# A change to a kernel

A Trainium2 kernel in raw Bass for eight cores. Each change is traced through the code before it is run; then its result is given, and at the end why.

## The inputs

The reference program's inputs, by name, type and shape, before any split over the cores:

~~~text
x: float32 [2, 2048, 512]
ctx_1024: float32 [2, 77, 512]
mask_BxS2_if1: int32 [2, 77]
L0_attn_W_q: float32 [512, 512]
L0_attn_W_k: float32 [512, 512]
L0_attn_W_v: float32 [512, 512]
L0_xattn_Wq: float32 [512, 512]
L0_xattn_Wk: float32 [512, 512]
L0_xattn_Wv: float32 [512, 512]
L0_xattn_Wo: float32 [512, 512]
L0_ffn_w1: float32 [2048, 512]
L0_ffn_b1: float32 [2048]
L0_ffn_w2: float32 [512, 2048]
L0_ffn_b2: float32 [512]
L1_attn_W_q: float32 [512, 512]
L1_attn_W_k: float32 [512, 512]
L1_attn_W_v: float32 [512, 512]
L1_attn_W_o: float32 [512, 512]
L1_attn_beta_param: float32 [16]
L1_xattn_w_sim: float32 [1536]
L1_xattn_b_sim: float32 [1]
L1_xattn_W_qv: float32 [2048, 512]
L1_xattn_b_qv: float32 [512]
L1_ffn_ln_scale: float32 [512]
L1_ffn_ln_bias: float32 [512]
L1_ffn_attn_w: float32 [512, 512]
L1_ffn_attn_b: float32 [512]
L1_ffn_gate_w: float32 [8, 512]
L1_ffn_w1: float32 [8, 512, 2048]
L1_ffn_b1: float32 [8, 2048]
L1_ffn_w2: float32 [8, 2048, 512]
L1_ffn_b2: float32 [8, 512]
L1_ffn_next_w: float32 [512, 512]
L1_ffn_next_b: float32 [512]
~~~

## The kernel

This version passes the check below. Parts that the changes do not touch are left out, as marked.

~~~python
from contextlib import ExitStack
import concourse.bass as bass
from concourse import mybir
F32 = mybir.dt.float32
BF16 = mybir.dt.bfloat16
I32 = mybir.dt.int32
ALU = mybir.AluOpType
ACT = mybir.ActivationFunctionType
AX_X = mybir.AxisListType.X
P = 128
B = 2
CORES = 8
PARTS = CORES // B
S = 2048
D = 512
DC = D // P
TB = S // P
OWN = TB // PARTS
LN_EPS = 1e-5
K = 77
H = 16
DK = D // H
HC = P // DK
# ... lines 24 to 30 left out
def run_stages(eng, stages, n=TB):
    for i in range(n + max(lag for lag, _ in stages)):
        for lag, stage in stages:
            if 0 <= i - lag < n:
                stage(i - lag, (i - lag) % 2)
# ... lines 36 to 63 left out
def l0_attention(nc, d, x, own, store, q_hat, gf, x0, ffn, ffn_raw, ffn_in, ident, ones, minus_half, consts):
    with ExitStack() as ctx:
# ... lines 66 to 92 left out
        ps = ph.banks()
        psT, psG = ps[:, 0], ps[:, 7]
# ... lines 95 to 141 left out
        def _(pool):
# ... lines 143 to 149 left out
            def layernorm_scale(t, p):
                reached(pool, mv_ready, t)
                freed(pool, rstd_ready, t)
                carry_wait(nc, pool, consts)
                nc.gpsimd.tensor_scalar(var_eps[:, p:p + 1], mv[:, p, 1:2], LN_EPS, None, ALU.add).then_inc(var_ready, 1)
                reached(pool, var_ready, t)
                nc.gpsimd.tensor_tensor(rstd[:, p:p + 1], var_eps[:, p:p + 1], minus_half[:, 0:1],
                                        ALU.pow).then_inc(rstd_ready, 1)
# ... lines 158 to 173 left out
        def _(dve):
            def normalise(t, p):
                dve.wait_ge(x_in[p], t // 2 * 16 + 16)
                nc.vector.bn_stats(stats[:, p, :], x[:, t]).then_inc(stats_done, 1)
                reached(dve, stats_done, t)
                carry_wait(nc, dve, consts)
                nc.vector.bn_aggr(mv[:, p, :], stats[:, p, :]).then_inc(mv_ready, 1)
                reached(dve, rstd_ready, t)
                freed(dve, xnT_psum, t)
                nc.vector.tensor_scalar(xn[:, p, :], x[:, t], mv[:, p, 0:1], rstd[:, p:p + 1],
                                        ALU.subtract, ALU.mult).then_inc(xn_ready, 1)
# ... lines 185 to 301 left out
        self.bias = ph.sb("bias", [P, 2, K], BF16)
# ... lines 303 to 313 left out
def l0_cross_attention(nc, d, x, q_hat, gf, x0, ffn, ident, identb, ones, minus_half, eps, consts):
    with ExitStack() as ctx:
# ... lines 316 to 327 left out
        ntop = ph.sb("ntop", [P, 2, H])
# ... lines 329 to 335 left out
        mean = ph.sb("mean", [P, 2])
# ... lines 337 to 342 left out
        ps = ph.banks()
        psT, psQ, psV, psY = ps[:, 0], ps[:, 1], ps[:, 6], ps[:, 7]
        psS = lambda j: ps[:, 2 + j % 2, 0:HC * K].rearrange("t (n k) -> t n k", n=HC)
        psW = psY[:, 0:2]
        psP = lambda g: ps[0:K, 4 + g % 2]
# ... lines 348 to 366 left out
        def _(pool):
# ... lines 368 to 370 left out
            def layernorm_scale(t, p):
                reached(pool, mv_ready, t)
                freed(pool, xn_ready, t)
                nc.gpsimd.tensor_tensor(var_eps[:, p:p + 1], mv[:, p, 1:2], eps[:], ALU.add).then_inc(var_ready, 1)
                reached(pool, var_ready, t)
                nc.gpsimd.tensor_tensor(rstd[:, p:p + 1], var_eps[:, p:p + 1], minus_half[:, 0:1],
                                        ALU.pow).then_inc(rstd_ready, 1)
# ... lines 378 to 388 left out
        def _(dve):
            def statistics(t, p):
                reached(dve, moved_ready, t)
                nc.vector.tensor_tensor(x[:, t], x[:, t], moved[:, p], ALU.add).then_inc(x_moved, 1)
                reached(dve, x_moved, t)
                carry_wait(nc, dve, consts)
                nc.vector.bn_stats(stats[:, p, :], x[:, t]).then_inc(stats_done, 1)
                reached(dve, stats_done, t)
                freed(dve, xn_ready, t)
                carry_wait(nc, dve, consts)
                nc.vector.bn_aggr(mv[:, p, :], stats[:, p, :]).then_inc(mv_ready, 1)
            def normalise(t, p):
                reached(dve, rstd_ready, t)
                freed(dve, xnT_psum, t)
                nc.vector.tensor_scalar(xn[:, p, :], x[:, t], mv[:, p, 0:1], rstd[:, p:p + 1],
                                        ALU.subtract, ALU.mult).then_inc(xn_ready, 1)
# ... lines 405 to 409 left out
            def tops(chunks):
                def stage(t, p):
                    for j in chunks:
                        reached(dve, scores, t, j + 1, DC)
                        freed(dve, exp_ready, t, j + 1, DC)
                        nc.vector.tensor_reduce(ntop[:, p, j * HC:(j + 1) * HC], psS(j), AX_X, ALU.max,
                                                negate=True).then_inc(top_ready, 1)
# ... lines 417 to 468 left out
            def peak(t, p):
                reached(dve, new_xn_ready, t)
                nc.vector.tensor_reduce(bound[:, p, 0:1], new_xn[:], AX_X, ALU.max,
                                        apply_absolute_value=True).then_inc(peak_ready, 1)
# ... lines 473 to 494 left out
        def _(act):
# ... lines 496 to 511 left out
            def high_xn(t, p):
                reached(act, xnT_psum, t)
                freed(act, qT_psum, t)
                nc.scalar.copy(xh[:, p].rearrange(flat), psT).then_inc(xh_ready, 1)
            def keep_pT(chunks):
                def stage(t, p):
                    for g in chunks:
# ... lines 519 to 523 left out
                        nc.scalar.copy(pT[:, g % 2].rearrange("k n t -> k (n t)"), psP(g)).then_inc(pT_ready, 1)
# ... lines 525 to 536 left out
            def integers(t, p):
                reached(act, rounded, t)
                nc.scalar.activation(ffn.early[:, t], new_xn[:], ACT.Copy, bias=-ROUND).then_inc(integers_ready, 1)
# ... lines 540 to 542 left out
        def _(pe):
# ... lines 544 to 558 left out
            def queries(t, p):
# ... lines 560 to 608 left out
            def weight_sum(t, p):
                if t == MEAN_AT:
                    pe.wait_ge(sum_ready, 1)
                    pe.wait_ge(x_added, MEAN_AT - 4)
                    nc.tensor.matmul(psW, ones[:], sum1[:], start=True, stop=True).then_inc(sum_psum, 1)
# ... lines 614 to 633 left out
def l0_ffn(nc, d, x, ffn, inf, attn_in, ident, identb, ones, minus_half, eps, consts):
    with ExitStack() as ctx:
# ... lines 636 to 639 left out
        ps = ph.banks()
# ... lines 641 to 656 left out
        psT = ps[:, 0, 0:D // 2].bitcast(BF16)
        psH = lambda n: ps[:, 1 + n]
# ... lines 659 to 733 left out
        def _(dve):
            def statistics(t, p):
                nc.vector.bn_stats(stats[:, p, :], x[:, t + EARLY]).then_inc(stats_done, 1)
# ... lines 737 to 741 left out
            def normalise(t, p):
                reached(dve, rs_own, t, 2, 6)
                freed(dve, qx_ready, t)
                nc.vector.tensor_scalar(xn[:, p, :], x[:, t + EARLY], mv[:, p, 0:1], rs[:, p, 1:2],
                                        ALU.subtract, ALU.mult).then_inc(xn_ready, 1)
            def top_x(t, p):
                reached(dve, xn_ready, t)
                freed(dve, ax_own, t, 1, 2)
                nc.vector.tensor_reduce(ax[:, p, 0:1], xn[:, p, :], AX_X, ALU.max,
                                        apply_absolute_value=True).then_inc(top_ready, 1)
# ... lines 752 to 757 left out
            def quantise(t, p):
                reached(dve, ax_own, t, 1, 2)
                nc.vector.reciprocal(ax[:, p, 2:3], ax[:, p, 1:2]).then_inc(ax_own, 1)
# ... lines 761 to 767 left out
            def bias(t, p):
# ... lines 769 to 787 left out
            def inverse_h(t, p):
                reached(dve, ah_own, t, 1, 2)
                nc.vector.reciprocal(ah[:, p, 2:3], ah[:, p, 1:2]).then_inc(ah_own, 1)
# ... lines 791 to 807 left out
        def _(act):
            def keep_qxT(t, p):
                reached(act, qxT_psum, t)
                freed(act, h_psum, t, 4, 4)
                nc.scalar.copy(qxT[:, p].rearrange("p c t -> p (c t)"), psT).then_inc(qxT_ready, 1)
# ... lines 813 to 820 left out
            def integers_of_x(t, p):
# ... lines 822 to 824 left out
                nc.scalar.activation(qx[:, p], xn[:, p], ACT.Copy, bias=-ROUND).then_inc(qx_ready, 1)
# ... lines 826 to 830 left out
            def scale_h(t, p):
                reached(act, kh_ready, t)
                nc.scalar.activation(hid[:, p], hid[:, p], ACT.Copy, scale=ah[:, p, 3:4], bias=ROUND).then_inc(h_rounded, 1)
# ... lines 834 to 893 left out
        self.norm = ph.sb("norm", [P, 2, DC])
        self.attn_bias = ph.sb("attn_bias", [P, DC])
# ... lines 896 to 899 left out
        self.ntop = ph.sb("ntop", [P, TB])
        self.parts = ph.sb("parts", [3 * 32, K], BF16)
        self.first_rows = ph.sb("first_rows", [3 * 32, P], BF16)
# ... lines 903 to 906 left out
        self.inner_bias = ph.sb("inner_bias", [P, DC])
        self.w2h, self.w2l = (ffn.first[:, n].rearrange("p (c n) -> p c n", c=DC) for n in range(2))
        self.raw_w, self.raw_inner = (inf.room(u).rearrange("p (c n) -> p c n", c=DC) for u in (6, 7))
# ... lines 910 to 915 left out
def l1_attention(nc, d, x, own, inf, late, ident, identb, ones, minus_half, eps, consts):
    with ExitStack() as ctx:
# ... lines 918 to 922 left out
        expo, relu = (inf.room(1)[:, n * 2 * D:(n + 1) * 2 * D].rearrange("p (w c s t) -> p w c s t", w=2, c=DC, s=2)
# ... lines 924 to 954 left out
        ps = ph.banks()
# ... lines 956 to 962 stand in the diff
        names = ("stats_done mv_ready rs_ready one_made mask_made xn_ready xnT_psum xh_ready xl_ready q_psum q_expo q_relu "
                 "q_read k_psum k_expo k_relu k_read v_psum v_ready sq_ready sk_ready skT_psum sk_kept readout "
                 "den_ready rden_ready beta_ready vprev_ready vd_ready fm_ready u_psum m_ready scores "
                 "top_ready shifted e_ready pair_ready inv_ready invr_ready pT_psum pT_ready pv mixed_ready "
                 "a_ready aT_psum ah_ready al_ready y_psum x_added beta_made picked_ready chosen").split()
        (stats_done, mv_ready, rs_ready, one_made, mask_made, xn_ready, xnT_psum, xh_ready, xl_ready, q_psum, q_expo, q_relu,
         q_read, k_psum, k_expo, k_relu, k_read, v_psum, v_ready, sq_ready, sk_ready, skT_psum, sk_kept, readout,
         den_ready, rden_ready, beta_ready, vprev_ready, vd_ready, fm_ready, u_psum, m_ready, scores,
         top_ready, shifted, e_ready, pair_ready, inv_ready, invr_ready, pT_psum, pT_ready, pv, mixed_ready,
# ... lines 972 to 985 left out
        def once(stage):
            return lambda t, p: stage() if t == 0 else None
        def finish(stage):
            return lambda t, p: stage() if t == TB - 1 else None
        def each(stage):
            return lambda t, p: stage(t) if t < DC else None
        @block.sync
        def _(sp):
# ... lines 994 to 996 left out
            sp.dma_start(late.norm[:], d["ln"]).then_inc(late.small_in, 16)
            sp.dma_start(late.attn_bias[:], d["b_f1a"]).then_inc(late.small_in, 16)
            sp.dma_start(late.raw_w, d["w_x1_2"]).then_inc(late.w2_in, 16)
            sp.dma_start(late.raw_inner, d["w_f1a"]).then_inc(late.inner_in, 16)
# ... lines 1001 to 1003 left out
        def _(pool):
# ... lines 1005 to 1011 left out
            def layernorm_scale(t, p):
                reached(pool, mv_ready, t)
                freed(pool, xn_ready, t)
                steps = [(rs[:, p, 0:1], mv[:, p, 1:2], eps[:], ALU.add),
                         (rs[:, p, 1:2], rs[:, p, 0:1], minus_half[:, 0:1], ALU.pow),
                         (rs[:, p, 2:3], mv[:, p, 0:1], rs[:, p, 1:2], ALU.mult),
                         (rs[:, p, 3:4], rs[:, p, 2:3], minus_one[:], ALU.mult)]
                for n, (to, a, b, op) in enumerate(steps):
                    if n:
                        reached(pool, rs_ready, t, n, 4)
                    nc.gpsimd.tensor_tensor(to, a, b, op).then_inc(rs_ready, 1)
# ... lines 1023 to 1053 left out
        def _(dve):
# ... lines 1055 to 1061 left out
            def common_row():
                crow, parts = late.crow, late.parts
                middle, last = slice(32, 64), slice(64, 96)
                nc.vector.memset(late.first_rows[:], 0.0).then_inc(late.rows_zero, 1)
                dve.wait_ge(late.rows_zero, 1)
                for n in range(3):
                    nc.vector.memset(late.first_rows[32 * n:32 * n + 1], 1.0).then_inc(late.rows_made, 1)
                dve.wait_ge(late.crow_psum, 1)
                nc.vector.tensor_scalar(crow[:], psRow, late.bsim[:], None, ALU.add).then_inc(late.crow_ready, 1)
                dve.wait_ge(late.crow_ready, 1)
                nc.vector.tensor_copy(parts[:], crow[0:96]).then_inc(late.crow_part, 1)
                dve.wait_ge(late.crow_part, 1)
                nc.vector.tensor_tensor(crow[middle], crow[middle], parts[middle], ALU.subtract).then_inc(late.crow_part, 1)
                nc.vector.tensor_tensor(crow[last], crow[last], parts[last], ALU.subtract).then_inc(late.crow_part, 1)
                dve.wait_ge(late.crow_part, 3)
                nc.vector.tensor_copy(parts[middle], crow[middle]).then_inc(late.crow_part, 1)
                nc.vector.tensor_copy(parts[last], crow[last]).then_inc(late.crow_part, 1)
                dve.wait_ge(late.crow_part, 5)
# ... lines 1080 to 1088 stand in the diff
                reached(dve, new_stats_done, t)
                freed(dve, new_rs_ready, t, 3, 4)
# ... lines 1091 to 1098 left out
            def sim_tops(t, p):
                reached(dve, sim_psum, t)
                nc.vector.tensor_reduce(late.ntop[:, t:t + 1], psSim, AX_X, ALU.max, negate=True).then_inc(sim_top, 1)
            def low_inner(c):
# ... lines 1103 to 1106 left out
            def statistics(t, p):
                nc.vector.bn_stats(stats[:, p, :], x[:, t]).then_inc(stats_done, 1)
                reached(dve, stats_done, t)
                freed(dve, rs_ready, t, 3, 4)
                carry_wait(nc, dve, consts)
                nc.vector.bn_aggr(mv[:, p, :], stats[:, p, :]).then_inc(mv_ready, 1)
# ... lines 1113 to 1135 left out
            def read_memory(s):
                def stage(t, p):
# ... lines 1138 to 1140 left out
                    nc.vector.tensor_scalar(flat_den, psM[:, :, :, DK], 1e-6, None, ALU.add).then_inc(den_ready, 1)
                    reached(dve, den_ready, t, s + 1, 2)
                    nc.vector.reciprocal(rden[:, s], den[:, s]).then_inc(rden_ready, 1)
# ... lines 1144 to 1158 left out
            def remember(s):
                def stage(t, p):
                    reached(dve, u_psum, t, s + 1, 2)
                    for g in range(HC):
                        r = slice(g * DK, (g + 1) * DK)
                        block = memory[r].rearrange("p c (g n) -> p c g n", g=HC)[:, :, g]
                        nc.vector.tensor_tensor(block, psM[r, :, g], block, ALU.add).then_inc(m_ready, 1)
                return stage
            def shift(t, p):
# ... lines 1168 to 1170 left out
                nc.vector.tensor_reduce(top[:, p], masked, AX_X, ALU.max).then_inc(top_ready, 1)
# ... lines 1172 to 1175 left out
            def combine(t, p):
                reached(dve, pv, t)
                nc.vector.reciprocal(inv[:, p].rearrange("p (r c n) -> p r c n", r=2, c=DC),
                                     psP[:, :, :, :, DK]).then_inc(inv_ready, 1)
# ... lines 1180 to 1189 left out
            def choose_last():
                k = OWN - 1
# ... lines 1192 to 1197 left out
                nc.vector.tensor_tensor(x[:, t], psB, x[:, t], ALU.add).then_inc(x_added, 1)
            run_stages(dve, [(4, shift), (3, read_memory(0)), (5, low_a), (6, finish(choose_last)), (6, new_statistics),
# ... lines 1200 to 1206 stand in the diff
            halves = "p (c s t) -> p c s t"
            def normalise(t, p):
                reached(act, rs_ready, t, 4, 4)
                freed(act, xnT_psum, t)
                nc.scalar.activation(xn[:, p, :], x[:, t], ACT.Identity, scale=rs[:, p, 1:2],
                                     bias=rs[:, p, 3:4]).then_inc(xn_ready, 1)
            def high_xn(t, p):
                reached(act, xnT_psum, t)
                freed(act, v_psum, t)
                nc.scalar.copy(xh[:, p].rearrange(flat), psT).then_inc(xh_ready, 1)
            def high_a(t, p):
                reached(act, aT_psum, t)
                freed(act, y_psum, t)
                nc.scalar.copy(ah[:, p].rearrange(flat), psT).then_inc(ah_ready, 1)
            def new_normalise(t, p):
                reached(act, new_rs_ready, t, 4, 4)
                reached(act, chosen, t)
                nc.scalar.activation(x[:, t], x[:, t], ACT.Identity, scale=new_rs[:, p, 1:2],
                                     bias=new_rs[:, p, 3:4]).then_inc(new_ready, 1)
# ... lines 1226 to 1229 left out
            def keep_sk(t, p):
                reached(act, skT_psum, t)
                freed(act, u_psum, t, 2, 2)
                nc.scalar.copy(sk[:, p], psT).then_inc(sk_kept, 1)
            def keep_pT(t, p):
                for g in range(2):
                    reached(act, pT_psum, t, g + 1, 2)
                    nc.scalar.copy(pT[:, g].rearrange(flat), psS[:, g * 512:(g + 1) * 512]).then_inc(pT_ready, 1)
            def keep_q(t, p):
# ... lines 1239 to 1241 left out
                nc.scalar.activation(expo[:, 0], view, ACT.Exp).then_inc(q_expo, 1)
# ... lines 1243 to 1245 left out
            def keep_k(t, p):
# ... lines 1247 to 1249 left out
                nc.scalar.activation(expo[:, 1], view, ACT.Exp).then_inc(k_expo, 1)
# ... lines 1251 to 1264 left out
            def exponentials(t, p):
                reached(act, shifted, t)
                nc.scalar.activation(score[:, p], score[:, p], ACT.Exp).then_inc(e_ready, 1)
# ... lines 1268 to 1270 left out
            def high_inner(c):
                act.wait_ge(late.inner_in, 16)
                nc.scalar.activation(late.inner_h[:, c], late.raw_inner[:, c], ACT.Copy,
                                     scale=late.norm[:, 0, c:c + 1]).then_inc(late.inner_high, 1)
# ... lines 1275 to 1280 left out
            nc.scalar.activation(rest[:].rearrange("p (r c n) -> p r c n", r=2, c=DC),
                                 beta[:].rearrange("p (c r n) -> p r c n", r=2, c=DC), ACT.Copy, scale=-1.0, bias=1.0).then_inc(beta_made, 1)
# ... lines 1283 to 1286 left out
        def _(pe):
            def turn_a(t, p):
# ... lines 1289 to 1294 left out
            def turn_xn(t, p):
                reached(pe, xn_ready, t)
                freed(pe, al_ready, t, back=4)
                freed(pe, sk_kept, t, back=2)
                freed(pe, xl_ready, t, back=1)
                for c in range(DC):
                    mm = nc.tensor.transpose(psT[:, c * P:(c + 1) * P], xn[:, p, c * P:(c + 1) * P], ident[:])
                mm.then_inc(xnT_psum, 1)
            def turn_sk(t, p):
                reached(pe, sk_ready, t)
                freed(pe, xl_ready, t, back=-1)
                freed(pe, al_ready, t, back=3)
                freed(pe, sk_kept, t, back=1)
                for c in range(DC):
                    mm = nc.tensor.transpose(psT[:, c * P:(c + 1) * P], skq[:, p, c, 1:3], ident[:])
                mm.then_inc(skT_psum, 1)
# ... lines 1311 to 1317 stand in the diff
                mm.then_inc(newT_psum, 1)
            def similarity(t, p):
# ... lines 1320 to 1324 left out
                nc.tensor.matmul(psSim, late.first_rows[:], late.parts[:], start=True, stop=False)
                for n, (s, w) in enumerate([(new_h, late.gh), (new_l, late.gh), (new_h, late.gl)]):
                    for c in range(DC):
                        mm = nc.tensor.matmul(psSim, s[:, p, c], w[:, c], start=False, stop=n == 2 and c == DC - 1)
                mm.then_inc(sim_psum, 1)
            def common_row():
                pe.wait_ge(late.wide_ready, DC)
# ... lines 1332 to 1345 stand in the diff
                    if s == 0:
                        freed(pe, m_ready, t, 2 * HC, 2 * HC, back=1)
                    else:
                        reached(pe, m_ready, t, HC, 2 * HC)
                    for c in range(DC):
                        mm = nc.tensor.matmul(psM[:, c].rearrange("p g n -> p (g n)"),
                                              skq[:, p, c, 2 * s:2 * s + 2], memory[:, c], start=True, stop=True)
                    mm.then_inc(readout, 1)
                return stage
            def sum_update(s):
                def stage(t, p):
                    r = rows[s]
                    reached(pe, sk_kept, t)
                    reached(pe, vd_ready, t, s + 1, 2)
                    reached(pe, fm_ready, t, s + 1, 2)
                    for h in range(H):
                        c, g = divmod(h, HC)
                        mm = nc.tensor.matmul(psM[g * DK:(g + 1) * DK, c, g], sk[r, p, h * DK:(h + 1) * DK],
                                              vd[r, p, h], start=True, stop=True)
                    mm.then_inc(u_psum, 1)
                return stage
# ... lines 1367 to 1382 left out
            def queries(t, p):
# ... lines 1384 to 1411 left out
            def turn_probs(t, p):
                reached(pe, e_ready, t)
                pairs = score[:, p].rearrange("t (j n) k -> t j (n k)", n=2)
                for g in range(2):
                    for n in range(4):
                        mm = nc.tensor.transpose(psS[:, (4 * g + n) * P:(4 * g + n + 1) * P], pairs[:, 4 * g + n], ident[:])
                    mm.then_inc(pT_psum, 1)
            def attend(t, p):
                reached(pe, pair_ready, t, 4, 4)
                for g in range(2):
                    reached(pe, pT_ready, t, g + 1, 2)
                    for c in range(DC):
                        j = 2 * c + g
                        for s in range(2):
# ... lines 1426 to 1433 stand in the diff
    if value > 0:
# ... lines 1435 to 1442 left out
def l1_context_and_ffn(nc, d, x, own, out, stored, inf, late, ident, ones, minus_half, eps, consts):
    flat = "p c t -> p (c t)"
    INNER_STEPS = 6
    with ExitStack() as ctx:
# ... lines 1447 to 1458 left out
        ntop = ph.sb("ntop", [P, OWN])
        minus_one = ph.sb("minus_one", [P, 1])
        one_made = ph.sem("one_made")
        col = ph.sb("col", [P, 8])
        weights = ph.sb("weights", [P, TB, DK])
        hc = ph.sb("hc", [P, DC])
        bias = ph.sb("bias", [P, D])
        ctx_rows = ph.sb("ctx_rows", [K, D])
        expo = ph.sb("expo", [P, OWN, K])
# ... lines 1468 to 1482 left out
        xL, xs, last = x[:, 0:OWN], x[:, OWN:2 * OWN], x[:, 14:16]
        xsh, xsl = (x[:, n].bitcast(BF16).rearrange("p (b c t) -> p b c t", b=2, c=DC) for n in (8, 9))
        hid = x[:, 10].rearrange("p (b t) -> p b t", b=2)
# ... lines 1486 to 1493 stand in the diff
        raw_in = [ph.sem(f"raw_in{r}") for r in range(RING)]
        (bias_in, rows_in, w03_in, next_in, v_in, next_high, next_low, stats_done, mv_ready, rs_ready, xn_ready,
# ... lines 1496 to 1504 stand in the diff
            "inv_ready probs_ready pT_psum pT_ready hq_psum xf_ready z_ready zh_ready zl_ready z_used b_added "
# ... lines 1506 to 1514 left out
        def own_freed(eng, sem, k, n=1, per=1, back=2):
            freed(eng, sem, k, n, per, back, OWN)
# ... lines 1517 to 1521 left out
        def _(sp):
            sp.dma_start(bias[:], d["b_x1"]).then_inc(bias_in, 16)
# ... lines 1524 to 1539 left out
            sp.wait_ge(stored, OWN * 16)
        @block.gpsimd
        def _(pool):
            tt = nc.gpsimd.tensor_tensor
            def layernorm_scale(t, p):
                reached(pool, mv_ready, t)
                own_freed(pool, xn_ready, t)
                steps = [(rs[:, p, 0:1], mv[:, p, 1:2], eps[:], ALU.add),
                         (rs[:, p, 1:2], rs[:, p, 0:1], minus_half[:, 0:1], ALU.pow),
                         (rs[:, p, 2:3], mv[:, p, 0:1], rs[:, p, 1:2], ALU.mult),
                         (rs[:, p, 3:4], rs[:, p, 2:3], minus_one[:], ALU.mult)]
                for n, (to, a, b, op) in enumerate(steps):
                    if n:
                        reached(pool, rs_ready, t, n, 4)
                    tt(to, a, b, op).then_inc(rs_ready, 1)
            def low_next(c):
                pool.wait_ge(next_high, c + 1)
                tt(next_l[:, c], next_raw[:, c], next_h[:, c], ALU.subtract).then_inc(next_low, 1)
            def low_first(g):
# ... lines 1559 to 1570 stand in the diff
                tt(xf[:, p], xh[:, k].rearrange(flat), xl[:, k].rearrange(flat), ALU.add).then_inc(xf_ready, 1)
            def add_bias(k, p):
# ... lines 1573 to 1575 left out
                tt(own[:, k], own[:, k], bias[:], ALU.add).then_inc(b_added, 1)
            def inner_roots(k, p):
# ... lines 1578 to 1580 left out
                own_freed(pool, xs_ready, k)
# ... lines 1582 to 1584 left out
                for n, (to, a, b, op) in enumerate(steps):
                    if n:
                        reached(pool, root_ready, k, n, INNER_STEPS)
# ... lines 1588 to 1599 stand in the diff
            run_stages(pool, [(1, inner_roots)], OWN)
            for c in range(DC):
                low_next(c)
            for t in range(OWN):
# ... lines 1604 to 1606 left out
        def _(dve):
            def statistics(t, p):
                nc.vector.bn_stats(stats[:, p, :], own[:, t]).then_inc(stats_done, 1)
            def aggregate(t, p):
                reached(dve, stats_done, t)
                own_freed(dve, rs_ready, t, 3, 4)
                carry_wait(nc, dve, consts)
                nc.vector.bn_aggr(mv[:, p, :], stats[:, p, :]).then_inc(mv_ready, 1)
            def low_xn(t, p):
                reached(dve, xh_ready, t)
                nc.vector.tensor_tensor(xl[:, t].rearrange(flat), psT(p), xh[:, t].rearrange(flat),
                                        ALU.subtract).then_inc(xl_ready, 1)
            def tops(t, p):
                reached(dve, sim_psum, t)
# ... lines 1621 to 1632 stand in the diff
            def scaled_weights(c):
                if c == 0:
                    dve.wait_ge(hc_ready, 1)
                    dve.wait_ge(w03_in, 32)
                if c >= 2:
                    dve.wait_ge(wcl_ready, c - 1)
                nc.vector.scalar_tensor_tensor(out=wc[:, c % 2], in0=w3[:, c], scalar=hc[:, c:c + 1], in1=w0[:, c],
                                               op0=ALU.mult, op1=ALU.add).then_inc(wc_ready, 1)
# ... lines 1641 to 1646 stand in the diff
                reached(dve, inv_ready, k)
                own_freed(dve, pT_psum, k)
                nc.vector.tensor_scalar(probs[:, p], expo[:, k], inv[:, k:k + 1], None, ALU.mult).then_inc(probs_ready, 1)
            def product(k, p):
                reached(dve, hq_psum, k)
                reached(dve, xf_ready, k)
                own_freed(dve, zl_ready, k)
                nc.vector.tensor_tensor(z[:, p], psH, xf[:, p], ALU.mult).then_inc(z_ready, 1)
            def low_z(k, p):
                reached(dve, zh_ready, k)
                own_freed(dve, z_used, k)
# ... lines 1658 to 1697 left out
            def last_bias_add(e, n):
                dve.wait_ge(n_psum, e * TE + n + 1)
                at_least(dve, x_added, e * TE + n - 1)
# ... lines 1701 to 1715 stand in the diff
            low_xn(2, 0)
            tops(1, 1)
# ... lines 1718 to 1742 stand in the diff
            dve.wait_ge(wl_ready, FIRST)
            for g in range(UNITS):
# ... lines 1745 to 1757 left out
        def _(act):
# ... lines 1759 to 1767 left out
            def normalise(t, p):
                reached(act, rs_ready, t, 4, 4)
                nc.scalar.activation(own_n[:, t], own[:, t], ACT.Identity, scale=rs[:, p, 1:2],
                                     bias=rs[:, p, 3:4]).then_inc(xn_ready, 1)
            def high_xn(t, p):
                reached(act, xnT_psum, t)
                nc.scalar.copy(xh[:, t].rearrange(flat), psT(p)).then_inc(xh_ready, 1)
            def exponentials(k, p):
                reached(act, top_ready, k)
                nc.scalar.activation(expo[:, k], psS, ACT.Exp, bias=ntop[:, k:k + 1],
                                     accum_out=total[:, k:k + 1]).then_inc(exp_ready, 1)
            def mean_exponentials():
                act.wait_ge(npeak_ready, 1)
                nc.scalar.activation(weights[:], late.ntop[:].unsqueeze(2).to_broadcast([P, TB, DK]), ACT.Exp,
                                     scale=-1.0, bias=col[:, 2:3], accum_out=col[:, 3:4]).then_inc(w_ready, 1)
# ... lines 1783 to 1785 left out
            def keep_sums():
                act.wait_ge(mean_psum, 1)
                nc.scalar.copy(sums, psM).then_inc(sums_ready, 1)
            def high_scaled_weights(c):
                act.wait_ge(wc_ready, c + 1)
                nc.scalar.copy(wch[:, c], wc[:, c % 2]).then_inc(wch_ready, 1)
            def keep_pT(k, p):
                reached(act, pT_psum, k)
                nc.scalar.copy(pT[:, k], psP).then_inc(pT_ready, 1)
# ... lines 1795 to 1798 left out
            def high_xs(k, p):
                reached(act, xsT_psum, k)
                own_freed(act, a_psum, k)
                nc.scalar.copy(xsh[:, p].rearrange(flat), psT(p)).then_inc(xsh_ready, 1)
            def high_a(k, p):
                reached(act, a_psum, k)
                for c in range(DC):
                    nc.scalar.activation(xah[:, c, k], psX(p)[:, c * P:(c + 1) * P], ACT.Identity,
                                         bias=late.inner_bias[:, c:c + 1]).then_inc(ah_ready, 1)
            def result(e):
                act.wait_ge(used, (e + 1) * FC)
                at_least(act, n_psum, e * TE)
                for j in range(DC):
                    nc.scalar.activation(eh[:, j], psE(j), ACT.Identity, bias=b2[:, e, j:j + 1]).then_inc(eh_ready, 1)
# ... lines 1813 to 1844 stand in the diff
            run_stages(act, [(2, high_xs), (3, high_a)], OWN)
            act.wait_ge(v_in, 48)
            for g in range(UNITS):
# ... lines 1848 to 1854 left out
                nc.scalar.activation(hid[:, g % 2], psU(g), ACT.Gelu, bias=b1[:, e, f:f + 1]).then_inc(gelu_done, 1)
# ... lines 1856 to 1866 left out
        def _(pe):
            def turn(bank, tile):
                for c in range(DC):
                    mm = nc.tensor.transpose(bank[:, c * P:(c + 1) * P], tile[:, c * P:(c + 1) * P], ident[:])
                return mm
            def turn_xn(t, p):
                reached(pe, xn_ready, t)
                own_freed(pe, xl_ready, t)
                turn(psT(p), own_n[:, t]).then_inc(xnT_psum, 1)
            def similarity(t, p):
                reached(pe, xl_ready, t)
                own_freed(pe, top_ready, t, back=1)
                own_freed(pe, exp_ready, t, back=1)
                nc.tensor.matmul(psS, late.first_rows[:], late.parts[:], start=True, stop=False)
                for n, (s, w) in enumerate([(xh[:, t], late.gh), (xl[:, t], late.gh), (xh[:, t], late.gl)]):
                    for c in range(DC):
                        mm = nc.tensor.matmul(psS, s[:, c], w[:, c], start=False, stop=n == 2 and c == DC - 1)
                mm.then_inc(sim_psum, 1)
            def context_w1(c):
                if c == 0:
                    pe.wait_ge(late.w1_in, 16)
# ... lines 1888 to 1895 stand in the diff
                                          stop=t >= TB - HC)
                mm.then_inc(mean_psum, 1)
            def mean():
                pe.wait_ge(sums_ready, 1)
                pe.wait_ge(rsum_ready, 1)
                for c in range(DC):
                    mm = nc.tensor.matmul(psC[:, c:c + 1], sums[:, c * P:(c + 1) * P], col[:, 5:6], start=True, stop=True)
                mm.then_inc(hc_psum, 1)
            def turn_probs(k, p):
                reached(pe, probs_ready, k)
                own_freed(pe, pT_ready, k, back=1)
                nc.tensor.transpose(psP, probs[:, p], ident[:]).then_inc(pT_psum, 1)
# ... lines 1908 to 1914 stand in the diff
                    mm = nc.tensor.matmul(psH[:, c * P:(c + 1) * P], ctx_rows[:, c * P:(c + 1) * P], pT[:, k],
                                          start=True, stop=True)
                mm.then_inc(hq_psum, 1)
# ... lines 1918 to 1923 stand in the diff
                reached(pe, zl_ready, k)
                for s, w in [(zh, late.w2h), (zl, late.w2h), (zh, late.w2l)]:
                    for c in range(DC):
                        mm = nc.tensor.matmul(psY(k), s[:, p, c], w[:, c], start=False, stop=False)
                mm.then_inc(z_used, 1)
# ... lines 1929 to 1934 left out
            def turn_xs(k, p):
                reached(pe, xs_ready, k)
                own_freed(pe, xsl_ready, k)
                turn(psT(p), xs[:, k]).then_inc(xsT_psum, 1)
            def inner(k, p):
                reached(pe, xsl_ready, k)
                if k == 0:
                    pe.wait_ge(top_ready, OWN)
                    pe.wait_ge(exp_ready, OWN)
                    pe.wait_ge(z_ready, OWN)
# ... lines 1945 to 1973 left out
            def last_projection(e, n):
                at_least(pe, biased, e * TE + n - 1)
                pe.wait_ge(next_low, DC)
                for c in range(DC):
                    pe.wait_ge(el_ready, e * DC + c + 1)
                    for m, (s, w) in enumerate([(eh, next_h), (el, next_h), (eh, next_l)]):
# ... lines 1980 to 1986 stand in the diff
            weighted_sums()
            similarity(0, 0)
# ... lines 1989 to 2008 stand in the diff
            for g in range(UNITS):
                up(g)
# ... lines 2011 to 2017 left out
def build(nc, d, out):
    with ExitStack() as ctx:
# ... lines 2020 to 2022 left out
        ident = ph.sb("ident", [P, P])
        ones = ph.sb("ones", [P, P])
# ... lines 2025 to 2031 left out
        with nc.Block() as block:
            @block.gpsimd
            def _(pool):
                nc.gpsimd.memset(ident[:], 0.0).then_inc(made, 1)
                nc.gpsimd.memset(ones[:], 1.0).then_inc(made, 1)
# ... lines 2037 to 2114 left out
~~~

## The check

Each version is built for the chip and then run in the instruction-level simulator with its race detector on. The run must end, and the outputs must be finite and agree with the reference within bounds. A version can fail by a data race, a semaphore race, a deadlock, NaN or inf, wrong values, a read of memory that it has not written, or a refusal by the build. The simulator fills memory that was never written with NaN and refuses most reads of bytes that still belong to an earlier tile.

## Change 1, to the kernel above

~~~diff
--- before.py
+++ after.py
@@ -956,7 +956,7 @@
         psT, psA, psB = ps[:, 0], ps[:, 1], ps[:, 2]
         psS = ps[:, 3:5].rearrange("p b n -> p (b n)")
         psNew = ps[:, 5]
-        psSim, psRow, psBias = ps[:, 5, 0:K], ps[:, 5, P:P + K], ps[:, 5, 2 * P:2 * P + DC]
+        psSim, psRow = ps[:, 5, 0:K], ps[:, 5, P:P + K]
         psP = ps[:, 3:5, 0:H * (DK + 1) // 2].rearrange("p r (c n k) -> p r c n k", c=DC, n=2)
         psM = (ps[:, 6:8].rearrange("p b (c n) -> p (b c) n", c=2)[:, :, 0:HC * (DK + 1)]
                .rearrange("p c (g n) -> p c g n", g=HC))
@@ -1080,9 +1080,6 @@
                 nc.vector.tensor_tensor(crow[last], crow[last], parts[last], ALU.subtract).then_inc(late.crow_part, 1)
                 dve.wait_ge(late.crow_part, 6)
                 nc.vector.tensor_copy(parts[last], crow[last]).then_inc(late.crow_part, 1)
-            def inner_bias():
-                dve.wait_ge(late.bias_psum, DC)
-                nc.vector.tensor_tensor(late.inner_bias[:], psBias, late.attn_bias[:], ALU.add).then_inc(late.bias_ready, 1)
             def new_statistics(t, p):
                 reached(dve, x_added, t)
                 nc.vector.bn_stats(new_stats[:, p, :], x[:, t]).then_inc(new_stats_done, 1)
@@ -1200,7 +1197,7 @@
                              (3, remember(0)), (7, sim_tops), (2, sigma_q),
                              (1, low_xn), (0, statistics), (4, combine), (3, read_memory(1)), (2, sigma_k),
                              (6, low_new), (5, residual), (3, remember(1)), (1, once(context_weights)),
-                             (3, once(common_row)), (5, once(inner_bias)), (10, each(low_inner))])
+                             (5, once(common_row)), (10, each(low_inner))])
         @block.scalar
         def _(act):
             flat = "p c t -> p (c t)"
@@ -1311,7 +1308,7 @@
             def turn_new(t, p):
                 reached(pe, new_ready, t)
                 if t == 0:
-                    pe.wait_ge(late.bias_ready, 1)
+                    pe.wait_ge(late.crow_ready, 1)
                 freed(pe, sim_top, t, back=1)
                 for c in range(DC):
                     mm = nc.tensor.transpose(psNew[:, c * P:(c + 1) * P], x[:, t, c * P:(c + 1) * P], ident[:])
@@ -1332,14 +1329,6 @@
                 for c in range(DC):
                     mm = nc.tensor.matmul(psRow, late.wide[:, c], late.ctxT[:, c], start=c == 0, stop=c == DC - 1)
                 mm.then_inc(late.crow_psum, 1)
-            def inner_bias():
-                pe.wait_ge(late.crow_ready, 1)
-                pe.wait_ge(late.inner_in, 16)
-                for j in range(DC):
-                    for c in range(DC):
-                        mm = nc.tensor.matmul(psBias[:, j:j + 1], late.raw_inner[:, c, j * P:(j + 1) * P],
-                                              late.norm[:, 1, c:c + 1], start=c == 0, stop=c == DC - 1)
-                    mm.then_inc(late.bias_psum, 1)
             def read_memory(s):
                 def stage(t, p):
                     reached(pe, sq_ready, t, 2, 2)
@@ -1426,8 +1415,7 @@
                             mm = nc.tensor.matmul(psP[rows[s], g, c].rearrange("t n k -> t (n k)"), pT[:, g, c, rows[s]],
                                                   vpair[:, p, s, j].rearrange("t n k -> t (n k)"), start=True, stop=True)
                 mm.then_inc(pv, 1)
-            run_stages(pe, [(2, once(common_row)), (4, once(inner_bias)),
-                            (3, turn_sk), (3, read_memory(0)), (5, turn_a), (2, queries), (4, turn_probs), (3, sum_update(0)),
+            run_stages(pe, [(5, once(common_row)), (3, turn_sk), (3, read_memory(0)), (5, turn_a), (2, queries), (4, turn_probs), (3, sum_update(0)),
                             (1, turn_xn), (2, keys), (7, similarity), (4, attend), (3, read_memory(1)), (2, values),
                             (6, turn_new), (5, out_projection), (3, sum_update(1)), (3, local_scores)])
 def at_least(eng, sem, value):
@@ -1486,8 +1474,9 @@
         hh, hl = (x[:, 11].bitcast(BF16)[:, n * 2 * TN:(n + 1) * 2 * TN].rearrange("p (b t) -> p b t", b=2) for n in range(2))
         eh, el = (x[:, n].bitcast(BF16).rearrange("p (c t) -> p c t", c=DC) for n in (12, 13))
         ps = ph.banks()
-        psT, psS, psH, psP, psM = (lambda p: ps[:, p]), ps[:, 2, 0:K], ps[:, 3], ps[0:K, 7, 0:P], ps[:, 3]
-        psC = ps[:, 3, 0:DC]
+        psT, psS, psH, psP, psM = (lambda p: ps[:, p]), ps[:, 2, 0:K], ps[:, 3], ps[0:K, 7, 0:P], ps[:, 6]
+        psTops, psPeak, psSum = ps[0:1, 5, 0:P], ps[:, 5, P:P + 1], ps[:, 5, P + 1:P + 2]
+        psC, psBias = ps[:, 5, P + 2:P + 2 + DC], ps[:, 5, P + 8:P + 8 + DC]
         psW = ps[0:K, 4]
         psY, psX = (lambda k: ps[:, 4 + k]), (lambda p: ps[:, 2 + p])
         psU, psE, psN = (lambda u: ps[:, u % 2, 0:TN]), (lambda j: ps[:, 4 + j, 0:TN]), (lambda n: ps[:, 2 + n % 2])
@@ -1496,9 +1485,9 @@
          xnT_psum, xh_ready, xl_ready, sim_psum, top_ready, exp_ready) = (ph.sem(n) for n in (
             "bias_in rows_in w03_in next_in v_in next_high next_low stats_done mv_ready rs_ready xn_ready "
             "xnT_psum xh_ready xl_ready sim_psum top_ready exp_ready").split())
-        (peak_ready, peak_known, npeak_ready, w_ready, sum_known, rsum_ready, mean_psum, sums_ready, hc_psum, hc_ready,
+        (peak_ready, tops_turned, top_known, peak_spread, npeak_ready, w_ready, sum_known, rsum_ready, mean_psum, sums_ready, hc_psum, hc_ready,
          wc_ready, wch_ready, wcl_ready) = (ph.sem(n) for n in (
-            "peak_ready peak_known npeak_ready w_ready sum_known rsum_ready mean_psum sums_ready hc_psum hc_ready "
+            "peak_ready tops_turned top_known peak_spread npeak_ready w_ready sum_known rsum_ready mean_psum sums_ready hc_psum hc_ready "
             "wc_ready wch_ready wcl_ready").split())
         (inv_ready, probs_ready, pT_psum, pT_ready, hq_psum, xf_ready, z_ready, zh_ready, zl_ready, z_used, b_added,
          y_psum, x_ready) = (ph.sem(n) for n in (
@@ -1559,12 +1548,6 @@
                 pool.wait_ge(wh_ready, g + 1)
                 tt(wl[:, g].rearrange("p w c t -> p (w c t)"), raw[:, g], wh[:, g].rearrange("p w c t -> p (w c t)"),
                    ALU.subtract).then_inc(wl_ready, 1)
-            def peak():
-                pool.wait_ge(peak_ready, 1)
-                nc.gpsimd.partition_all_reduce(col[:, 1:2], col[:, 0:1], P, bass.bass_isa.ReduceOp.max).then_inc(peak_known, 1)
-            def sum_weights():
-                pool.wait_ge(w_ready, 1)
-                nc.gpsimd.partition_all_reduce(col[:, 4:5], col[:, 3:4], P, bass.bass_isa.ReduceOp.add).then_inc(sum_known, 1)
             def whole_xn(k, p):
                 reached(pool, xl_ready, k)
                 own_freed(pool, z_ready, k)
@@ -1588,12 +1571,7 @@
                     tt(to, a, b, op).then_inc(root_ready, 1)
             nc.gpsimd.memset(minus_one[:], -1.0).then_inc(one_made, 1)
             pool.wait_ge(one_made, 1)
-            peak()
-            layernorm_scale(0, 0)
-            layernorm_scale(1, 1)
-            sum_weights()
-            layernorm_scale(2, 0)
-            layernorm_scale(3, 1)
+            run_stages(pool, [(0, layernorm_scale)], OWN)
             run_stages(pool, [(0, whole_xn), (0, add_bias)], OWN)
             for g in range(FIRST):
                 low_first(g)
@@ -1621,12 +1599,15 @@
                 nc.vector.tensor_reduce(ntop[:, t:t + 1], psS, AX_X, ALU.max, negate=True).then_inc(top_ready, 1)
             def peak():
                 nc.vector.tensor_reduce(col[:, 0:1], late.ntop[:], AX_X, ALU.min, negate=True).then_inc(peak_ready, 1)
+            def top_of_all():
+                dve.wait_ge(tops_turned, 1)
+                nc.vector.tensor_reduce(col[0:1, 1:2], psTops, AX_X, ALU.max, negate=True).then_inc(top_known, 1)
             def minus_peak():
-                dve.wait_ge(peak_known, 1)
-                nc.vector.tensor_scalar(col[:, 2:3], col[:, 1:2], -1.0, None, ALU.mult).then_inc(npeak_ready, 1)
+                dve.wait_ge(peak_spread, 1)
+                nc.vector.tensor_copy(col[:, 2:3], psPeak).then_inc(npeak_ready, 1)
             def inverse_sum():
                 dve.wait_ge(sum_known, 1)
-                nc.vector.reciprocal(col[:, 5:6], col[:, 4:5]).then_inc(rsum_ready, 1)
+                nc.vector.reciprocal(col[:, 5:6], psSum).then_inc(rsum_ready, 1)
             def keep_means():
                 dve.wait_ge(hc_psum, 1)
                 nc.vector.tensor_copy(hc[:], psC).then_inc(hc_ready, 1)
@@ -1641,6 +1622,9 @@
             def low_scaled_weights(c):
                 dve.wait_ge(wch_ready, c + 1)
                 nc.vector.tensor_tensor(wcl[:, c], wc[:, c % 2], wch[:, c], ALU.subtract).then_inc(wcl_ready, 1)
+            def inner_bias():
+                dve.wait_ge(late.bias_psum, DC)
+                nc.vector.tensor_tensor(late.inner_bias[:], psBias, late.attn_bias[:], ALU.add).then_inc(late.bias_ready, 1)
             def divide(k, p):
                 reached(dve, exp_ready, k)
                 nc.vector.reciprocal(inv[:, k:k + 1], total[:, k:k + 1]).then_inc(inv_ready, 1)
@@ -1701,15 +1685,14 @@
                 nc.vector.tensor_tensor(last[:, n % 2], psN(n), last_bias[:], ALU.add).then_inc(biased, 1)
             peak()
             statistics(0, 0)
+            top_of_all()
             aggregate(0, 0)
             minus_peak()
-            statistics(1, 1)
-            aggregate(1, 1)
-            inverse_sum()
-            for k in (2, 3):
+            for k in range(1, OWN):
                 statistics(k, k % 2)
                 aggregate(k, k % 2)
             low_xn(0, 0)
+            inverse_sum()
             low_xn(1, 1)
             tops(0, 0)
             divide(0, 0)
@@ -1718,25 +1701,26 @@
             divide(1, 1)
             keep_means()
             low_xn(3, 1)
+            scaled_weights(0)
+            product(0, 0)
             tops(2, 0)
             divide(2, 0)
-            product(0, 0)
             low_z(0, 0)
+            scaled_weights(1)
+            product(1, 1)
             tops(3, 1)
             divide(3, 1)
-            product(1, 1)
+            inner_bias()
             low_z(1, 1)
-            scaled_weights(0)
-            scaled_weights(1)
+            low_scaled_weights(0)
             product(2, 0)
-            low_scaled_weights(0)
+            low_scaled_weights(1)
             low_z(2, 0)
+            scaled_weights(2)
             product(3, 1)
-            low_scaled_weights(1)
             low_z(3, 1)
-            scaled_weights(2)
+            low_scaled_weights(2)
             scaled_weights(3)
-            low_scaled_weights(2)
             low_scaled_weights(3)
             run_stages(dve, [(0, residual), (1, inner_normalise), (2, low_xs), (3, low_a)], OWN)
             dve.wait_ge(v_in, 48)
@@ -1813,32 +1797,32 @@
             def last_gelu(e, n):
                 act.wait_ge(biased, e * TE + n + 1)
                 nc.scalar.activation(last[:, n % 2], last[:, n % 2], ACT.Gelu).then_inc(last_ready, 1)
+            mean_exponentials()
             normalise(0, 0)
-            mean_exponentials()
             normalise(1, 1)
             high_xn(0, 0)
             normalise(2, 0)
             high_xn(1, 1)
+            normalise(3, 1)
             keep_context()
-            normalise(3, 1)
-            keep_sums()
             exponentials(0, 0)
             high_xn(2, 0)
+            keep_sums()
             exponentials(1, 1)
             high_xn(3, 1)
             keep_pT(0, 0)
             exponentials(2, 0)
+            high_scaled_weights(0)
             keep_pT(1, 1)
             high_z(0, 0)
             exponentials(3, 1)
             keep_pT(2, 0)
+            high_scaled_weights(1)
             high_z(1, 1)
             keep_pT(3, 1)
-            high_scaled_weights(0)
-            high_scaled_weights(1)
             high_z(2, 0)
+            high_scaled_weights(2)
             high_z(3, 1)
-            high_scaled_weights(2)
             high_scaled_weights(3)
             for g in range(FIRST):
                 high_weights(g)
@@ -1888,8 +1872,22 @@
                 mm = nc.tensor.matmul(psW, late.ctxT[:, c], late.raw_w[:, c], start=c == 0, stop=c == DC - 1)
                 if c == DC - 1:
                     mm.then_inc(late.cw_psum, 1)
+            def turn_tops():
+                pe.wait_ge(peak_ready, 1)
+                nc.tensor.transpose(psTops, col[:, 0:1], ident[:]).then_inc(tops_turned, 1)
+            def spread_peak():
+                pe.wait_ge(top_known, 1)
+                nc.tensor.matmul(psPeak, ones[0:1], col[0:1, 1:2], start=True, stop=True).then_inc(peak_spread, 1)
+            def inner_bias():
+                pe.wait_ge(late.inner_in, 16)
+                for j in range(DC):
+                    for c in range(DC):
+                        mm = nc.tensor.matmul(psBias[:, j:j + 1], late.raw_inner[:, c, j * P:(j + 1) * P],
+                                              late.norm[:, 1, c:c + 1], start=c == 0, stop=c == DC - 1)
+                    mm.then_inc(late.bias_psum, 1)
             def weighted_sums():
                 pe.wait_ge(w_ready, 1)
+                nc.tensor.matmul(psSum, ones[:], col[:, 3:4], start=True, stop=True).then_inc(sum_known, 1)
                 for t in range(TB):
                     g = t % HC
                     mm = nc.tensor.matmul(psM[g * DK:(g + 1) * DK], weights[:, t], x[:, t], start=t < HC,
@@ -1908,7 +1906,6 @@
             def context_means(k, p):
                 if k == 0:
                     pe.wait_ge(rows_in, 16)
-                    pe.wait_ge(hc_ready, 1)
                 reached(pe, pT_ready, k)
                 own_freed(pe, z_ready, k, back=1)
                 for c in range(DC):
@@ -1918,6 +1915,10 @@
             def project_context(k, p):
                 if k == 0:
                     pe.wait_ge(late.cw_kept, 1)
+                if k == 1:
+                    pe.wait_ge(late.bias_ready, 1)
+                if k == 2:
+                    pe.wait_ge(sums_ready, 1)
                 if k == OWN - 1:
                     pe.wait_ge(pT_ready, OWN)
                 nc.tensor.matmul(psY(k), pT[:, k], late.cw1, start=True, stop=False)
@@ -1980,7 +1981,10 @@
                         mm = nc.tensor.matmul(psN(n), s[:, c, n * P:(n + 1) * P], w[:, c], start=m + c == 0,
                                               stop=m == 2 and c == DC - 1)
                 mm.then_inc(n_psum, 1)
-            for c in range(DC):
+            turn_tops()
+            context_w1(0)
+            spread_peak()
+            for c in range(1, DC):
                 context_w1(c)
             turn_xn(0, 0)
             turn_xn(1, 1)
@@ -1989,20 +1993,21 @@
             turn_xn(2, 0)
             similarity(1, 1)
             turn_xn(3, 1)
+            mean()
             turn_probs(0, 0)
-            mean()
             similarity(2, 0)
+            context_means(0, 0)
             turn_probs(1, 1)
-            context_means(0, 0)
             similarity(3, 1)
+            context_means(1, 1)
+            inner_bias()
             turn_probs(2, 0)
             project_context(0, 0)
-            context_means(1, 1)
+            context_means(2, 0)
+            project_context(1, 1)
             turn_probs(3, 1)
-            project_context(1, 1)
-            context_means(2, 0)
+            context_means(3, 1)
             project_context(2, 0)
-            context_means(3, 1)
             project_context(3, 1)
             run_stages(pe, [(0, project), (2, turn_xs), (3, inner)], OWN)
             pe.wait_ge(x_ready, OWN)
~~~

### Trace

1. The diff, hunk by hunk.
- l1_attention views: `psBias` (bank 5) goes; `psRow` and `psSim` stay in bank 5.
- l1 DVE: `inner_bias` goes; `common_row` moves from lag 3 to 5.
- l1 PE: `turn_new(0)` waits `crow_ready` in place of `bias_ready`; `inner_bias` goes; `common_row` moves from lag 2 to 5.
- Last phase views: `psM` moves from bank 3 to 6. `psC` moves to bank 5, joined by `psTops` (cols 0-127), `psPeak` (128), `psSum` (129) and `psBias` (136-139); `psC` takes 130-133.
- Semaphores: `peak_known` goes; `tops_turned`, `top_known` and `peak_spread` come.
- Pool: both partition reductions go; `layernorm_scale` runs four times in a row.
- DVE, ACT and PE: new reductions, `inner_bias`, and reordered calls. `context_means` loses its `hc_ready` wait; `project_context` gains `bias_ready` at k=1 and `sums_ready` at k=2.

2. l1 bank 5. PE `common_row` runs at i=5 and `turn_new(0)` at i=6. Can the transpose hit the bank while DVE reads `psRow`? The read increments `crow_ready`, and `turn_new(0)` has `pe.wait_ge(late.crow_ready, 1)`. Closed.

3. l1 progress. PE `common_row` needs `wide_ready`; the context-weight stage on DVE is at lag 1. DVE reaches `common_row` at the end of i=5, after stages fed by PE at i≤5, and PE needs the result only at i=6. `similarity(0)` is at i=7; its own waits on parts and rows are left out, and so is the storage of `wide`. Nothing printed closes a cycle.

4. Peak arithmetic. `col[:, 0:1]` holds -min(ntop), the top per partition. `transpose(psTops, col[:, 0:1], ident)` has K=128, M=1, N=128, so it gives [1,128] on partition 0. DVE writes the negated maximum to `col[0:1, 1:2]`. `matmul(psPeak, ones[0:1], col[0:1, 1:2])` has K=1, M=128, N=1, so every partition gets -peak. The copy to col 2 has the sign the old multiply gave. `psSum` is `ones.T @ col[:, 3]`, the old add over partitions. All operands are F32 tiles in SBUF with PSUM outputs, legal for PE. Each DVE read takes one PSUM input.

5. Bank 5 early users: `turn_tops` → `tops_turned` → DVE read → `top_known` → `spread_peak` → `peak_spread` → copy → `npeak_ready` → ACT exponentials → `w_ready` → `psSum` write → `sum_known` → reciprocal → `rsum_ready` → `mean`. Each PE write follows the preceding DVE read by semaphore. The Trainium skill's PSUM page says a first matmul clears bits over the bank, not data; no group in bank 5 stays open across another, so values stand.

6. After `mean`, DVE reads `psC` in `keep_means`. PE's next bank 5 writer is `inner_bias`, which waits only on `inner_in`, and the `hc_ready` wait was removed. Is this a collision? Before it PE runs `context_means(1, 1)`, whose `own_freed(pe, z_ready, k, back=1)` requires `z_ready` 1. That comes from `product(0, 0)`, issued after `scaled_weights(0)` with `dve.wait_ge(hc_ready, 1)`. The `psC` read is complete by then. Closed through that chain.

7. `psBias` is read by DVE after `bias_psum` reaches 4. `psY(1)` is also bank 5, and `project_context` at k=1 waits `bias_ready`. `late.inner_bias` is read by ACT `high_a` after `a_psum`, which PE issues after that wait. Closed.

8. Bank 6: `psM` is written after `w_ready`, read by `keep_sums`, and `sums_ready` is awaited in `mean` and again before `psY(2)`. Bank 3 is now `psH` alone until `inner`, guarded by `z_ready`. Bank 4: `psW` is guarded by `cw_kept`. Bank 7: `pT_ready` 4 precedes `psY(3)`.

9. Queue order, start. `minus_peak` needs PE's `spread_peak`, behind `context_w1(0)`, which needs only a DMA. ACT `mean_exponentials` comes first and needs `npeak_ready`; nothing before it on DVE needs ACT. Pool scale 2 needs `xn_ready` 1, available after `normalise(0)`. `inverse_sum` needs `weighted_sums`, which follows `turn_xn(1)`; that needs two `xn` and no DVE work past the aggregates.

10. Queue order, middle. Printed DVE has `low_xn(2)` and `tops(1)` between `divide(0)` and `divide(1)`. `similarity(1)` needs top 1 and exp 1; `exponentials(0)` precedes `keep_sums` on ACT. `exponentials(1)` needs `mean_psum`, already issued. DVE `product(1, 1)` now precedes `tops(3, 1)`: is that a cycle? It needs `hq_psum` 2. PE reaches `context_means(1)` after `similarity(3)`, which needs xl 4, top 3 and exp 3; `tops(2)` precedes the product. pT 2 needs ACT past `exponentials(2)` and `high_scaled_weights(0)`; `scaled_weights(0)` is earlier on DVE. No cycle. DVE `inner_bias` then waits on PE work directly behind `context_means(1)`.

11. Queue order, end. The body of `project_context` continues with `reached(pe, zl_ready, k)` and increments `z_used`. k=1 needs zl 2: `low_z(1)` needs `high_z(1)`, behind `keep_pT(2)` and wc 2, both available. `context_means(3)` needs z 3: `product(2)` needs hq 3 and zl 1. `low_z(2)` needs `high_z(2)` after `keep_pT(3)`, whose transpose follows `project_context(1)`. `high_scaled_weights(2)` sits before `high_z(3)` and needs wc 3; `scaled_weights(2)` needs wcl 1 and precedes `product(3)`. `low_z(3)` needs `z_used` 2, from k=1. `scaled_weights(3)` needs wcl 2. All advance.

12. The `wc` slots: c=2 overwrites slot 0 after `wcl_ready` 1, which implies ACT's read via `wch_ready`; c=3 likewise. The `stats` slots keep their reuse distance, and no wait stands directly before `bn_stats`, since every `statistics` follows a wait-free `peak()` or an `aggregate`.

13. `inner_bias` now reads `late.raw_inner` (`inf.room(7)`), `late.norm` and `late.attn_bias` one phase later. Would a DMA or tile of the last phase write room 7 first? `late.raw_w` in room 6 is still read there. The layouts of `w0`, `w3`, `wch`, `next_raw` and the ring, and the SP loads, are left out. No printed line overwrites room 7.

14. Weighing: banks, counts, shapes and signs hold, and the full queue walk ends. The riskiest visible access is `psBias` over the `psC` read, closed by `dve.wait_ge(hc_ready, 1)` before `z_ready` 1. The residual risk is the unprinted placement around room 7, which would surface as a race or wrong values. The forecast is a pass.

Verdict before the run: it passes the check (chance of passing: 73 in 100).

### Result

The version passed the check. It also gave the right result on a Trainium2 chip.

## Why change 1 passed

A near version failed with a data race:

~~~text
PsumBankConflict: PSUM bank conflict (core 0): PE WRITE(l1_banks) and the earlier DVE READ(l1_banks) both use PSUM bank 2, partitions 0-31, and nothing orders them: the earlier instruction is DVE instruction #1414 and engine PE is only synchronized with DVE instructions through #1413.
Prior Instruction I-14915 : DVE Reciprocal wait:S[l1_sum_known]>=1 out=[dt.float32@l1_col_set+5:[[8, 128], [1, 1]]] in=[dt.float32@l1_banks_set+1409:[[4096, 128], [1, 1]]]  update:S[l1_rsum_ready]++1
[cut]
~~~

From that version to this one (the hunks that bear on the fault; 5 others are left out):

~~~diff
--- before.py
+++ after.py
@@ -1475,7 +1475,7 @@
         eh, el = (x[:, n].bitcast(BF16).rearrange("p (c t) -> p c t", c=DC) for n in (12, 13))
         ps = ph.banks()
-        psT, psS, psH, psP, psM = (lambda p: ps[:, p]), (lambda p: ps[:, 2, p * P:p * P + K]), ps[:, 3], ps[0:K, 7, 0:P], ps[:, 6]
-        psTops, psPeak, psSum = ps[0:1, 2, 2 * P:3 * P], ps[:, 2, 3 * P:3 * P + 1], ps[:, 2, 3 * P + 1:3 * P + 2]
-        psC, psBias = ps[:, 2, 3 * P + 2:3 * P + 2 + DC], ps[:, 2, 3 * P + 8:3 * P + 8 + DC]
+        psT, psS, psH, psP, psM = (lambda p: ps[:, p]), ps[:, 2, 0:K], ps[:, 3], ps[0:K, 7, 0:P], ps[:, 6]
+        psTops, psPeak, psSum = ps[0:1, 5, 0:P], ps[:, 5, P:P + 1], ps[:, 5, P + 1:P + 2]
+        psC, psBias = ps[:, 5, P + 2:P + 2 + DC], ps[:, 5, P + 8:P + 8 + DC]
         psW = ps[0:K, 4]
         psY, psX = (lambda k: ps[:, 4 + k]), (lambda p: ps[:, 2 + p])
@@ -1860,10 +1860,10 @@
             def similarity(t, p):
                 reached(pe, xl_ready, t)
-                own_freed(pe, top_ready, t)
-                own_freed(pe, exp_ready, t)
-                nc.tensor.matmul(psS(p), late.first_rows[:], late.parts[:], start=True, stop=False)
+                own_freed(pe, top_ready, t, back=1)
+                own_freed(pe, exp_ready, t, back=1)
+                nc.tensor.matmul(psS, late.first_rows[:], late.parts[:], start=True, stop=False)
                 for n, (s, w) in enumerate([(xh[:, t], late.gh), (xl[:, t], late.gh), (xh[:, t], late.gl)]):
                     for c in range(DC):
-                        mm = nc.tensor.matmul(psS(p), s[:, c], w[:, c], start=False, stop=n == 2 and c == DC - 1)
+                        mm = nc.tensor.matmul(psS, s[:, c], w[:, c], start=False, stop=n == 2 and c == DC - 1)
                 mm.then_inc(sim_psum, 1)
             def context_w1(c):
~~~

The riskiest point is the reuse of a PSUM bank after DVE's `nc.vector.reciprocal(col[:, 5:6], psSum)`. In this version `psSum` is column 129 of bank 5. The next PE write there is the `psC` matmul in `mean()`, behind `pe.wait_ge(rsum_ready, 1)`, and `rsum_ready` is the increment of that very reciprocal.

The near version kept `psSum` in bank 2. The message's element offset 1409 is 2 × 512 + 385, and 385 is `3 * P + 1`. Bank 2 also held `psS(p)`. In the call lists printed for this version, which the hunks shown do not change, PE issues `weighted_sums()`, then `similarity(0, 0)`, which waits `xl_ready` 1. DVE issues `low_xn(0, 0)` directly before `inverse_sum()`. So PE was synchronised through #1413, likely `low_xn(0, 0)`, while the read is #1414. The message does not name the PE instruction; it is likely the first matmul of `similarity(0, 0)`. Different columns did not help: the rule, from the message and the Trainium skill's PSUM page, goes by bank and partition quadrant. The printed wait on `rsum_ready` stands only in the later `mean()`.

Moving `psTops`, `psPeak`, `psSum`, `psC` and `psBias` to bank 5 leaves `similarity` alone with its readers in bank 2 until `inner` writes `psX(0)` there; each reuse by `similarity` is guarded by `own_freed(pe, top_ready, t, back=1)` and the matching `exp_ready` line. The chip also gave the right result for this version; the near version on a chip: not run.

The trace in hindsight. The forecast was right. Step 5 decided it: it follows bank 5 access by access and ends at `rsum_ready` before `mean`. Step 6 closes the next reuse, `psC` to `psBias`, through `z_ready` 1.

Step 12 is false where it says "every `statistics` follows a wait-free `peak()` or an `aggregate`": `statistics(1, 1)` follows `minus_peak()`, which opens with `dve.wait_ge(peak_spread, 1)`. A `tensor_copy` stands between that wait and `bn_stats`, so its finding that no wait stands directly before `bn_stats` still holds.

Step 3 (storage of `wide`, the waits of `similarity`) and step 13 (room 7) rested on left-out lines. The pass settles both for this schedule in the simulator.

To carry over. When small PSUM results are packed into a bank, take each reader in turn and find the next write by another engine anywhere in that bank, then check that its wait covers that reader and not merely the instruction before it.
